# A change to a kernel

A Trainium2 kernel in raw Bass. Each change is traced through the code before it is run; then its result is given, and at the end why.

## The inputs

From the reference program:

~~~python
kernel_name = 'mk_vit_tower_cls_d1_tok_img768_r4_64a31e'
~~~

The reference program's inputs, by name, type and shape:

~~~text
x: float32 [4, 3, 512, 192]
cls_tok: float32 [1, 1, 192]
L0_tok_freq_bands: float32 [6]
L0_tok_W: float32 [192, 6912]
L0_attn_Wq: float32 [192, 64]
L0_attn_Wk: float32 [192, 64]
L0_attn_Wv: float32 [192, 192]
L0_attn_Wf: float32 [192, 64]
L0_attn_bf: float32 [64]
L0_attn_Wo: float32 [192, 192]
L0_attn_gamma: float32 [192]
L0_attn_beta: float32 [192]
L0_ffn_router_w: float32 [192, 8]
L0_ffn_w_gate: float32 [8, 192, 192]
L0_ffn_w_up: float32 [8, 192, 192]
L0_ffn_w_down: float32 [8, 192, 192]
L0_ffn_ws_gate: float32 [192, 768]
L0_ffn_ws_up: float32 [192, 768]
L0_ffn_ws_down: float32 [768, 192]
L0_ffn_sg_w: float32 [192, 1]
L0_ffn_sg_b: float32 [1]
~~~

## The kernel

This version passes the check below. Parts that the changes do not touch are left out, as marked.

~~~python
from contextlib import ExitStack
import numpy as np
import concourse.bass as bass
from concourse import mybir
F32 = mybir.dt.float32
F32R = mybir.dt.float32r
I32 = mybir.dt.int32
ALU = mybir.AluOpType
ACT = mybir.ActivationFunctionType
AX_X = mybir.AxisListType.X
P = 128
B = 4
C3 = 3
T = 512
D = 192
DB = D - P
NF = 6
M = 64
NE = 8
HS = 768
HID = HS + NE * D
NC = HID // P
NCS = HS // P
NT = T // P
J = C3 * D
JC = J // P
NG = 2 * JC + 1
SLOTS = 3
CLS = 2
NR = NE + 2
GLO = 32
GR = GLO + NE + 1
PIECES = 6
PC = NC // PIECES
LNS = 14
MAGIC = 1.5 * 2.0 ** 23
RSQRT_SEED = float(0x5F3759DF)
TWO_PI = float(np.float32(2.0 * np.pi))
HALF_PI = float(np.float32(0.5 * np.pi))
LN_EPS = 1e-5
DEN_EPS = 1e-6
MAX_ODDS = float(np.float32(1e6) - np.float32(1.0))
CLIP = 20.0
FAR = 1e30
TB0, G0, U0, M0, DN0, A0, A1, A2 = 0, 0, 1, 2, 3, 5, 6, 7
AT_X1, AT_QKV, AT_V23, AT_SCORES, AT_AV, AT_X2 = 2, 3, 4, 8, 9, 12
TK_WO, TK_X3, TK_LG, TK_GT = 1, 3, 4, 6
LT_WO, LT_X3, LT_LG = 13, 16, 17
AT_AHEAD = (13, 15)
CR = 6
ROUND_BANKS = ((A1, A0, A2), (A1, A0, A2), (G0, U0, A1))
UM = 16
AV_BANK, WO_BANK = (A2, A1), (A1, A0)
PACK = {}
for name_, cols_ in (("ident", P), ("causal", P), ("qk_a", 2 * M), ("qk_b", 2 * M), ("ff_a", 2 * M), ("ff_b", 2 * M),
                     ("v_a", D), ("v_b", D), ("neg_bf", 1), ("gb_a", 2), ("gb_b", 2), ("wr", 2 * NR), ("sgb", 1),
                     ("pick", NE + 1), ("rank", NE), ("o_a", D), ("o_b", D)):
    PACK[name_] = (sum(n for _, n in PACK.values()), cols_)
PACKED = sum(n for _, n in PACK.values())
def build(nc, xT, wT, freqs, cls_tok, packed, wgu, wd, out):
    with ExitStack() as ctx:
        def sb(name, shape, dt=F32):
            return ctx.enter_context(nc.sbuf_tensor(name, shape, dt))
        def sem(name):
            return ctx.enter_context(nc.semaphore(name))
        w_tok = sb("w_tok", [P, NG, 2 * 3, D])
        wa_hi = sb("wa_hi", [P, NC, 2, P], F32R)
        wa_lo = sb("wa_lo", [P, NC, 2, P], F32R)
        wb = sb("wb", [P, NC, 2, P], F32R)
        w_down = sb("w_down", [P, NC, D])
        pack = sb("pack", [P, PACKED])
        def part(name, lo=0, hi=P):
            c0, n = PACK[name]
            return pack[lo:hi, c0:c0 + n]
        wqk_a, wff_a, wv_a, wo_a, gb_a = (part(n) for n in ("qk_a", "ff_a", "v_a", "o_a", "gb_a"))
        wqk_b, wff_b, wv_b, wo_b = (part(n, DB, P) for n in ("qk_b", "ff_b", "v_b", "o_b"))
        gb_b, neg_bf, sgb = part("gb_b", 0, DB), part("neg_bf"), part("sgb")
        ident, causal, pick_raw = part("ident"), part("causal"), part("pick", 0, GR)
        rank = part("rank")
        wr_raw = part("wr").rearrange("p (h n) -> p h n", h=2)
        wra_hi, wra_lo, wrb = (sb(n, [P, NR], F32R) for n in ("wra_hi", "wra_lo", "wrb"))
        f_col = sb("f_col", [P, NF + 3])
        qk_scale, p_sign = sb("qk_scale", [P, 1]), sb("p_sign", [P, 1])
        half_pi, warm = sb("half_pi", [P, 1]), sb("warm", [P, 1])
        pick = sb("pick", [GR, NE + 1, P // 2], F32R)
        one = sb("one", [P, 1])
        with nc.sbuf_tensor("x", [P, JC + 1, T], F32) as x:
            pass
        last = sb("last", [P, JC + 1, T], F32R)
        feat = sb("feat", [P, SLOTS, 6, T])
        h, h2 = sb("h", [P, NT, D]), sb("h2", [P, NT, D])
        xn = sb("xn", [P, NT, D + DB])
        xt_a = sb("xt_a", [P, T])
# ... lines 94 to 118 left out
        ps = ctx.enter_context(nc.psum_tensor("ps", [P, 8, 512], F32))
        R_E, R_PHI, R_S, R_P, R_C, R_QK, R_K = range(7)
# ... lines 121 to 123 left out
        F_S, F_T, F_H = 0, 2, 3
        names = """w_small f_in wgu_raw wdown_in cls_in split_hi split_done router_split consts_ok
            n_raw n_ready r_raw r_ready sin_ready tok_group
            h_ready ln_step xn_ready xpose1 xta_ready xtb_ready qk_psum f_psum v01_psum v23_psum v_ready
            e_ready ee_ready odds_ready oddsc_ready s_ready scan_ready c_ready p_ready phi_ready
            qk_ready k_in at_psum at_diag at_rest state_psum state_ready av_psum den_ready rden_ready hh_ready hn_ready
            xpose2 nta_ready ntb_ready wo_psum h2_ready xn2_ready xpose3 xh_ready xl_ready
            lg_psum top_step dz_ready ez_ready gt_step gt_psum gate_ready
            g_psum u_psum m_psum silu_ready t_ready hid_ready down_ready out_ready out_dma
            gc_psum umc_psum siluc_ready tc_ready hidc_ready downc_ready outc_ready clsout_dma"""
        S = {n: sem(n) for n in names.split()}
        (w_small, f_in, wgu_raw, wdown_in, cls_in, split_hi, split_done, router_split, consts_ok,
         n_raw, n_ready, r_raw, r_ready, sin_ready, tok_group,
         h_ready, ln_step, xn_ready, xpose1, xta_ready, xtb_ready, qk_psum, f_psum, v01_psum, v23_psum, v_ready,
         e_ready, ee_ready, odds_ready, oddsc_ready, s_ready, scan_ready, c_ready, p_ready, phi_ready,
         qk_ready, k_in, at_psum, at_diag, at_rest, state_psum, state_ready, av_psum, den_ready, rden_ready, hh_ready, hn_ready,
         xpose2, nta_ready, ntb_ready, wo_psum, h2_ready, xn2_ready, xpose3, xh_ready, xl_ready,
         lg_psum, top_step, dz_ready, ez_ready, gt_step, gt_psum, gate_ready,
         g_psum, u_psum, m_psum, silu_ready, t_ready, hid_ready, down_ready, out_ready, out_dma,
         gc_psum, umc_psum, siluc_ready, tc_ready, hidc_ready, downc_ready, outc_ready, clsout_dma) = (S[n] for n in names.split())
        wt_in = [sem(f"wt_in{k}") for k in range(NG)]
        xc_in = [sem(f"xc_in{k}") for k in range(JC + 1)]
        def width(a):
            cls = a == 0
            return (CLS, CLS, 1) if cls else (T, P, NT)
        def tiles(a):
            if a == 0:
                return h_c, h2_c, xn_c, xhc_a, xlc_a, xhc_b, xlc_b, gatec_t
            if a == B:
                return h, h, xn, last[:, 0, :], last[:, 1, :], last[:, 2, :], last[0:DB, 3, :], last[0:GR, 4, :]
            return h, h2, xn, xh_a, xl_a, xh_b, xl_b, gate_t
        def score_place(j):
            return ((A2, 0), (A1, 0), (A0, 0), (A0, 2 * P))[j]
        def x_block(k):
            return k // 2 if k < 2 * JC else JC
        def x_parts(k):
            return 16 if k < 2 * JC else 32
        def f_index(k, i):
            return 3 * (k % 2) + i if k < 2 * JC else NF + i
        block = ctx.enter_context(nc.Block())
        @block.sync
        def _(sp):
            def load_x(b, k):
                sem_ = xc_in[k]
                if k < JC:
                    sp.dma_start(x[:, k, :], xT[b, k * P:(k + 1) * P, :]).then_inc(sem_, 16)
                else:
                    for half in range(2):
                        sp.dma_start(x[half * DB:(half + 1) * DB, k, :], xT[b, JC * P:J, :]).then_inc(sem_, 16)
            def load_wt(k):
                if k < 2 * JC:
                    j0 = (k // 2) * P
                    src = wT[j0:j0 + P, :, :].rearrange("j (c q i) o -> j c q (i o)", c=2, q=2)[:, :, k % 2, :]
                    sp.dma_start(w_tok[:, k, :, :].rearrange("p (c i) o -> p c (i o)", c=2), src).then_inc(wt_in[k], 16)
                else:
                    for half in range(2):
                        src = wT[JC * P:J, :, :].rearrange("j (c f) o -> j c f o", f=2)[:, :, half, :]
                        sp.dma_start(w_tok[half * DB:(half + 1) * DB, k, :, :], src).then_inc(wt_in[k], 16)
            for half in range(2):
                sp.dma_start(f_col[half * DB:(half + 1) * DB, :],
                             freqs[half:half + 1, :].to_broadcast([DB, NF + 3])).then_inc(f_in, 16)
            load_x(0, 0)
            load_wt(0)
            sp.dma_start(h_c[:, 0, :], cls_tok[0:1, :].to_broadcast([CLS, D])).then_inc(cls_in, 16)
            load_wt(1)
            sp.dma_start(pack[:, :], packed).then_inc(w_small, 16)
            def load_piece(p):
                if p >= 1:
                    sp.wait_ge(split_done, 2 * p)
                cut = slice(PC * p, PC * (p + 1))
                sp.dma_start(h2[:, :, :].rearrange("p a b -> p (a b)"),
                             wgu[0:P, cut, :].rearrange("k c n -> k (c n)")).then_inc(wgu_raw, 16)
                for half in range(2):
                    sp.dma_start(xn[half * DB:(half + 1) * DB, :, :].rearrange("p a b -> p (a b)")[:, 0:PC * 2 * P],
                                 wgu[P:D, cut, :].rearrange("k c n -> k (c n)")).then_inc(wgu_raw, 16)
            for k in range(2, NG):
                if k % 2 == 0:
                    load_x(0, x_block(k))
                load_wt(k)
            for p in range(PIECES):
                load_piece(p)
            sp.dma_start(w_down[:, :, :], wd.rearrange("(c p) d -> p c d", p=P)).then_inc(wdown_in, 16)
            def next_x(a):
                sp.wait_ge(r_ready, NG * (a + 1))
                for k in range(JC + 1):
                    load_x(a + 1, k)
            def store(b):
                sp.wait_ge(out_ready, b + 1)
                sp.dma_start(out[b, 1:T + 1, :].rearrange("(i p) d -> p i d", p=P), tiles(b + 1)[1][:, :, :]).then_inc(out_dma, 16)
            next_x(0)
            next_x(1)
            store(0)
            for a in range(2, B - 1):
                next_x(a)
                store(a - 1)
            store(B - 2)
            sp.wait_ge(outc_ready, NC // CR)
            for b in range(B):
                sp.dma_start(out[b, 0:1, :], h2_c[0:1, 0, :]).then_inc(clsout_dma, 16)
            store(B - 1)
            sp.wait_ge(out_dma, 16 * B)
            sp.wait_ge(clsout_dma, 16 * B)
        @block.gpsimd
        def _(pool):
            def rounds(a, k):
                q = NG * a + k
                if not (q < SLOTS):
                    pool.wait_ge(tok_group, q - SLOTS + 1)
                if a >= 2 and k == SLOTS - 1:
                    pool.wait_ge(down_ready, NC * (a - 1))
                if a == 0 and k == 0:
                    pool.wait_ge(f_in, 32)
                pool.wait_ge(xc_in[x_block(k)], x_parts(k) * (a + 1))
                for i in range(3):
                    fi = f_index(k, i)
                    ins = pool.tensor_scalar(feat[:, k % SLOTS, i, :], x[:, x_block(k), :], f_col[:, fi:fi + 1],
                                             MAGIC, ALU.mult, ALU.add)
                ins.then_inc(n_raw, 1)
                pool.wait_ge(n_raw, q + 1)
                pool.tensor_scalar(feat[:, k % SLOTS, 0:3, :], feat[:, k % SLOTS, 0:3, :], -MAGIC, 1.0,
                                   ALU.add, ALU.mult).then_inc(n_ready, 1)
            for a in range(B):
                for k in range(NG):
                    rounds(a, k)
        @block.scalar
        def _(act):
            def sines(a, k, halves=(0, 1)):
                q = NG * a + k
                if 0 in halves:
                    act.wait_ge(r_ready, q + 1)
                    act.activation(feat[:, k % SLOTS, 0:3, :], feat[:, k % SLOTS, 0:3, :], ACT.Sin,
                                   scale=TWO_PI).then_inc(sin_ready, 1)
                if 1 in halves:
                    act.activation(feat[:, k % SLOTS, 3:6, :], feat[:, k % SLOTS, 3:6, :], ACT.Sin,
                                   bias=half_pi[:, :], scale=-TWO_PI).then_inc(sin_ready, 1)
            def take_h(b):
                act.wait_ge(tok_group, NG * (b + 1))
                act.wait_ge(h2_ready, b + 1)
                for i in range(2):
                    ins = act.activation(h[:, 2 * i:2 * i + 2, :].rearrange("p a b -> p (a b)"),
                                         ps[:, TB0 + i, 0:2 * D], ACT.Copy)
                ins.then_inc(h_ready, 1)
            def attn1(a):
                W, TP, nt = width(a)
                act.wait_ge(xpose1, a + 1)
                act.activation(xt_a[:, 0:W], ps[:, A0, 0:W], ACT.Copy).then_inc(xta_ready, 1)
            def take_v(a, i):
                W, TP, nt = width(a)
# ... lines 272 to 276 left out
                ins = act.activation(v[0:TP, 2 * i:2 * i + n, 0:D],
                                     ps[0:TP, (A1, A0)[i], 0:n * D].rearrange("p (t d) -> p t d", d=D), ACT.Copy)
                if nt == 1 or i == 1:
                    ins.then_inc(v_ready, 1)
            def odds(a):
                W, TP, nt = width(a)
                act.wait_ge(f_psum, a + 1)
                act.activation(r[:, R_S, 0:W], ps[:, A0, 0:W], ACT.Exp, bias=neg_bf[:, :],
                               scale=-1.0).then_inc(odds_ready, 1)
                act.wait_ge(e_ready, a + 1)
                act.activation(r[:, R_E, 0:W], r[:, R_E, 0:W], ACT.Exp).then_inc(ee_ready, 1)
            def log_odds(a):
                W, TP, nt = width(a)
                act.wait_ge(oddsc_ready, a + 1)
                act.activation(r[:, R_S, 0:W], r[:, R_S, 0:W], ACT.Ln, bias=one[:, :], scale=1.0).then_inc(s_ready, 1)
            def powers(a):
                W, TP, nt = width(a)
                act.wait_ge(c_ready, a + 1)
                act.activation(r[:, R_P, 0:W], r[:, R_C, 0:W], ACT.Exp, scale=p_sign[:, :]).then_inc(p_ready, 1)
            def move_k(a):
                W, TP, nt = width(a)
                act.wait_ge(qk_ready, a + 1)
                act.dma_start(r[0:M, R_K, 0:W], r[M:P, R_QK, 0:W]).then_inc(k_in, 16)
            def attn2(a):
                take_v(a, 0)
                odds(a)
                if a >= 1:
                    take_v(a, 1)
                log_odds(a)
                powers(a)
                move_k(a)
            def attn3(a):
                act.wait_ge(at_diag, a + 1)
                for j in range(NT - 1):
                    bank, c0 = score_place(j)
                    ins = act.activation(at[:, j, P:T - P * j], ps[:, bank, c0 + P:c0 + T - P * j], ACT.Copy)
                ins.then_inc(at_rest, 1)
            def attn6(a):
                W, TP, nt = width(a)
                act.wait_ge(xpose2, a + 1)
                act.activation(xt_a[:, 0:W], ps[:, A0, 0:W], ACT.Identity, bias=gb_a[:, 1:2],
                               scale=gb_a[:, 0:1]).then_inc(nta_ready, 1)
            def attn8(a):
                W, TP, nt = width(a)
                _, _, _, xh_a_, _, xh_b_, _, _ = tiles(a)
                act.wait_ge(xpose3, a + 1)
                act.activation(xh_a_[:, 0:W], ps[:, A2, 0:W], ACT.Copy)
                act.activation(xh_b_[:, 0:W], ps[:, A1, 0:W], ACT.Copy).then_inc(xh_ready, 1)
            def router(a):
                W, TP, nt = width(a)
                act.wait_ge(dz_ready, a + 1)
                act.activation(ez[0:TP, 0:nt, :], dz[0:TP, 0:nt, :], ACT.Exp).then_inc(ez_ready, 1)
            def gates(a):
                W, TP, nt = width(a)
                gate_ = tiles(a)[-1]
                act.wait_ge(gt_psum, a + 1)
                act.activation(gate_[:, 0:W], ps[0:GR, A2, 0:W], ACT.Copy).then_inc(gate_ready, 1)
            def silu(f, c):
                q = NC * f + c
                act.wait_ge(g_psum, q + 1)
                if c >= 2:
                    act.wait_ge(t_ready, q - 1)
                act.activation(fr[:, F_S + c % 2, :], ps[:, G0, :], ACT.Silu).then_inc(silu_ready, 1)
            def cls_silu(n):
                act.wait_ge(gc_psum, n + 1)
                if n >= 1:
                    act.wait_ge(tc_ready, n)
                act.activation(act_c[:, 0, :], ps[:, ROUND_BANKS[n][0], 0:CR * CLS], ACT.Silu).then_inc(siluc_ready, 1)
            def split_hi_piece(p):
                act.wait_ge(wgu_raw, 48 * (p + 1))
                cut = slice(PC * p, PC * (p + 1))
                act.activation(wa_hi[:, cut, :, :].rearrange("p c t n -> p (c t n)"),
                               h2[:, :, :].rearrange("p a b -> p (a b)"), ACT.Copy).then_inc(split_hi, 1)
                act.activation(wb[:, cut, :, :].rearrange("p c t n -> p (c t n)"),
                               xn[:, :, :].rearrange("p a b -> p (a b)")[:, 0:PC * 2 * P], ACT.Copy).then_inc(split_hi, 1)
            act.wait_ge(consts_ok, 1)
            act.activation(warm[:, :], half_pi[:, :], ACT.Sin)
            sines(0, 0)
            sines(0, 1)
            sines(0, 2)
            attn1(0)
            sines(0, 3)
            act.wait_ge(consts_ok, 2)
            attn2(0)
            sines(0, 4)
            split_hi_piece(0)
            sines(0, 5)
            attn6(0)
            split_hi_piece(1)
            sines(0, 6)
            split_hi_piece(2)
            sines(0, 7)
            attn8(0)
            split_hi_piece(3)
            sines(0, 8)
            router(0)
            split_hi_piece(4)
            gates(0)
            split_hi_piece(5)
            take_h(0)
            sines(1, 0)
            sines(1, 1)
            sines(1, 2)
            attn1(1)
            sines(1, 3)
            odds(1)
            take_v(1, 0)
            sines(1, 4)
            take_v(1, 1)
            log_odds(1)
            powers(1)
            move_k(1)
            sines(1, 5)
            attn3(1)
            sines(1, 6)
            sines(1, 7)
            attn6(1)
            sines(1, 8)
            attn8(1)
            router(1)
            gates(1)
            take_h(1)
            cls_silu(0)
            for a in range(2, B + 1):
                for c in range(NC):
                    silu(a - 2, c)
                    if c == AT_X1:
                        attn1(a)
                    if c == AT_QKV:
                        odds(a)
                        take_v(a, 0)
                    if c == AT_V23:
                        log_odds(a)
                        take_v(a, 1)
                    if c == AT_V23 + 1:
                        powers(a)
                    if c == AT_V23 + 2:
                        move_k(a)
                    if c == AT_SCORES:
                        attn3(a)
                    if c == AT_X2:
                        attn6(a)
                    if a < B and c >= NC - 4:
                        sines(a, (c - NC + 4) // 2, [c % 2])
                    if a == B and c == LT_X3:
                        attn8(B)
                if a == B:
                    break
                for k in range(NG):
                    if 2 <= k + 1 < NG:
                        sines(a, k + 1)
                    if k == TK_X3:
                        attn8(a)
                    if k == TK_LG:
                        router(a)
                    if k == TK_GT:
                        gates(a)
                take_h(a)
                if a == 2:
                    cls_silu(1)
            cls_silu(2)
            router(B)
            gates(B)
            for c in range(NC):
                silu(B - 1, c)
        @block.vector
        def _(dve):
            def layernorm(src, dst, a, which, TP, nt, done, twice=False, parts=(0, 1, 2)):
                n0 = (3 * a + which) * LNS
                step = [0 if 0 in parts else 2]
                def next_(ins):
                    step[0] += 1
                    ins.then_inc(ln_step, 1)
                    dve.wait_ge(ln_step, n0 + step[0])
# ... lines 451 to 466 left out
                if 2 in parts:
# ... lines 468 to 473 left out
                    ins.then_inc(done, 1)
            def remainders(a, k):
                q = NG * a + k
                s = k % SLOTS
                dve.wait_ge(n_ready, q + 1)
                for i in range(3):
                    fi = f_index(k, i)
                    ins = dve.scalar_tensor_tensor(feat[:, s, i, :], x[:, x_block(k), :], f_col[:, fi:fi + 1],
                                                   feat[:, s, i, :], ALU.mult, ALU.subtract)
                ins.then_inc(r_raw, 1)
                dve.wait_ge(r_raw, q + 1)
                dve.tensor_scalar(feat[:, s, 3:6, :].bitcast(I32), feat[:, s, 0:3, :].bitcast(I32), 0x7FFFFFFF, None,
                                  ALU.bitwise_and).then_inc(r_ready, 1)
            def attn0(a, parts=(0, 1, 2)):
                W, TP, nt = width(a)
                h_, _, xn_ = tiles(a)[:3]
                if a == 0:
                    dve.wait_ge(cls_in, 16)
                elif 0 in parts:
                    dve.wait_ge(h_ready, a)
                    dve.wait_ge(xpose3, a)
                layernorm(h_, xn_, a, 0, TP, nt, xn_ready, parts=parts)
            def attn1(a):
                W, TP, nt = width(a)
                dve.wait_ge(xpose1, a + 1)
                dve.tensor_copy(xt_b[:, 0:W], ps[0:DB, A1, 0:W]).then_inc(xtb_ready, 1)
            def negatives(a):
                W, TP, nt = width(a)
                dve.wait_ge(qk_psum, a + 1)
                dve.tensor_scalar(r[:, R_E, 0:W], ps[:, A2, 0:W], 0.0, None, ALU.min).then_inc(e_ready, 1)
            def clip_odds(a):
                W, TP, nt = width(a)
                dve.wait_ge(odds_ready, a + 1)
                dve.tensor_scalar(r[:, R_S, 0:W], r[:, R_S, 0:W], MAX_ODDS, None, ALU.min).then_inc(oddsc_ready, 1)
                dve.wait_ge(ee_ready, a + 1)
                dve.scalar_tensor_tensor(r[:, R_PHI, 0:W], ps[:, A2, 0:W], 0.0, r[:, R_E, 0:W],
                                         ALU.max, ALU.add).then_inc(phi_ready, 1)
            def running_sum(a):
# ... lines 512 to 519 left out
            def weigh_qk(a):
                W, TP, nt = width(a)
                dve.wait_ge(p_ready, a + 1)
                dve.wait_ge(phi_ready, a + 1)
                dve.scalar_tensor_tensor(r[:, R_QK, 0:W], r[:, R_PHI, 0:W], qk_scale[:, 0:1], r[:, R_P, 0:W],
                                         ALU.mult, ALU.mult).then_inc(qk_ready, 1)
            def attn2(a):
                negatives(a)
                clip_odds(a)
                running_sum(a)
                weigh_qk(a)
            def attn3(a):
                W, TP, nt = width(a)
                dve.wait_ge(at_psum, a + 1)
                for j in range(nt):
                    bank, c0 = score_place(j)
                    ins = dve.tensor_tensor(at[0:TP, j, 0:TP], ps[0:TP, bank, c0:c0 + TP], causal[0:TP, 0:TP],
                                            ALU.mult)
                ins.then_inc(at_diag, 1)
            def make_state():
                dve.wait_ge(state_psum, 1)
                dve.tensor_scalar(state[:, :], ps[0:M, A1, 0:D + 1], r[0:M, R_K, 0:1], None,
                                  ALU.mult).then_inc(state_ready, 1)
            def divide(a):
# ... lines 544 to 560 left out
            def norm_heads(a, parts=(0, 1, 2)):
                W, TP, nt = width(a)
                xn_ = tiles(a)[2]
                layernorm(xn_, xn_, a, 1, TP, nt, hn_ready, parts=parts)
            def attn5(a):
                divide(a)
                norm_heads(a)
            def attn6(a):
                W, TP, nt = width(a)
                dve.wait_ge(xpose2, a + 1)
                dve.tensor_scalar(xt_b[:, 0:W], ps[0:DB, A2, 0:W], gb_b[:, 0:1], gb_b[:, 1:2], ALU.mult,
                                  ALU.add).then_inc(ntb_ready, 1)
            def attn7(a, parts=(0, 1, 2)):
                W, TP, nt = width(a)
                h_, h2_, xn_ = tiles(a)[:3]
                dve.wait_ge(wo_psum, a + 1)
                if 2 <= a < B:
                    dve.wait_ge(out_dma, 16 * (a - 1))
                n = min(2, nt)
                for i in range((nt + 1) // 2):
                    ins = dve.tensor_tensor(
                        h2_[0:TP, 2 * i:2 * i + n, :], h_[0:TP, 2 * i:2 * i + n, :],
                        ps[0:TP, WO_BANK[i], 0:n * D].rearrange("p (t d) -> p t d", d=D), ALU.add)
                ins.then_inc(h2_ready, 1)
                dve.wait_ge(h2_ready, a + 1)
                norm_rest(a, parts)
            def norm_rest(a, parts):
                W, TP, nt = width(a)
                _, h2_, xn_ = tiles(a)[:3]
                layernorm(h2_, xn_, a, 2, TP, nt, xn2_ready, twice=True, parts=parts)
            def attn8(a):
                W, TP, nt = width(a)
                _, _, _, xh_a_, xl_a_, xh_b_, xl_b_, _ = tiles(a)
                dve.wait_ge(xh_ready, a + 1)
                dve.tensor_tensor(xl_a_[:, 0:W], ps[:, A2, 0:W], xh_a_[:, 0:W].bitcast(F32), ALU.subtract)
                dve.tensor_tensor(xl_b_[:, 0:W], ps[0:DB, A1, 0:W], xh_b_[0:DB, 0:W].bitcast(F32),
                                  ALU.subtract).then_inc(xl_ready, 1)
            TOPS = 12
            def router(a):
                W, TP, nt = width(a)
                step = [0]
                def next_(ins):
                    step[0] += 1
                    ins.then_inc(top_step, 1)
                    dve.wait_ge(top_step, TOPS * a + step[0])
                L, L2, K = lg[0:TP, 0:nt, 0:NE], lg2[0:TP, 0:nt, :], key[0:TP, 0:nt, :]
                ranks = rank[0:TP, :].unsqueeze(1).to_broadcast([TP, nt, NE])
                def wide(t):
                    return t.unsqueeze(2).to_broadcast([TP, nt, NE])
                dve.wait_ge(lg_psum, a + 1)
                next_(dve.tensor_copy(lg[0:TP, 0:nt, :], ps[0:TP, A0, 0:16 * nt].rearrange(
                    "p (t n) -> p t n", n=16)[:, :, 0:NE + 1]))
                for row, (src, oh) in enumerate(((L, oh1[0:TP, 0:nt, :]), (L2, oh2[0:TP, 0:nt, :]))):
                    best, at_ = top[0:TP, 2 * row, 0:nt], top[0:TP, 2 * row + 1, 0:nt]
                    next_(dve.tensor_reduce(best, src, AX_X, ALU.max))
                    next_(dve.tensor_tensor(K, src, wide(best), ALU.is_equal))
                    next_(dve.tensor_tensor(K, K, ranks, ALU.mult))
                    next_(dve.tensor_reduce(at_, K, AX_X, ALU.max))
                    next_(dve.tensor_tensor(oh, K, wide(at_), ALU.is_equal))
                    if row == 0:
                        next_(dve.scalar_tensor_tensor(L2, oh, -FAR, L, ALU.mult, ALU.add))
                assert step[0] == TOPS
                dve.tensor_tensor(dz[0:TP, 0:nt, 0], top[0:TP, 2, 0:nt], top[0:TP, 0, 0:nt], ALU.subtract)
                dve.tensor_scalar(dz[0:TP, 0:nt, 1], lg[0:TP, 0:nt, NE], sgb[0:TP, 0:1], -1.0, ALU.add,
                                  ALU.mult).then_inc(dz_ready, 1)
                dve.wait_ge(ez_ready, a + 1)
                gstep = [0]
                def gnext(ins):
                    gstep[0] += 1
                    ins.then_inc(gt_step, 1)
                    dve.wait_ge(gt_step, 8 * a + gstep[0])
                e, iz_ = ez[0:TP, 0:nt, :], iz[0:TP, 0:nt, :]
                gnext(dve.tensor_scalar(iz_, e, 1.0, None, ALU.add))
                gnext(dve.reciprocal(iz_, iz_))
                dve.tensor_tensor(ga[0:TP, 0:nt, 1], e[:, :, 0], iz_[:, :, 0], ALU.mult)
                gnext(dve.tensor_scalar(ga[0:TP, 0:nt, 2], iz_[:, :, 1], -1.0, 1.0, ALU.mult, ALU.add))
                dve.tensor_tensor(ga[0:TP, 0:nt, 0], iz_[:, :, 0], ga[0:TP, 0:nt, 2], ALU.mult)
                gnext(dve.tensor_tensor(ga[0:TP, 0:nt, 1], ga[0:TP, 0:nt, 1], ga[0:TP, 0:nt, 2], ALU.mult))
                dve.tensor_tensor(oh1[0:TP, 0:nt, :], oh1[0:TP, 0:nt, :], wide(ga[0:TP, 0:nt, 0]), ALU.mult)
                gnext(dve.tensor_tensor(oh2[0:TP, 0:nt, :], oh2[0:TP, 0:nt, :], wide(ga[0:TP, 0:nt, 1]), ALU.mult))
                dve.tensor_tensor(gm[0:TP, 0:nt, 0:NE], oh1[0:TP, 0:nt, :], oh2[0:TP, 0:nt, :], ALU.add)
                gnext(dve.tensor_copy(gm[0:TP, 0:nt, NE], iz_[:, :, 1]))
                gnext(dve.tensor_copy(gm_hi[0:TP, 0:nt, :], gm[0:TP, 0:nt, :]))
                dve.tensor_copy(gt[0:TP, 0:nt, 0:NE + 1], gm_hi[0:TP, 0:nt, :].bitcast(F32))
                gnext(dve.tensor_tensor(gt[0:TP, 0:nt, GLO:GR], gm[0:TP, 0:nt, :], gm_hi[0:TP, 0:nt, :].bitcast(F32),
                                        ALU.subtract))
                assert gstep[0] == 8
            def hidden(f, c):
# ... lines 649 to 652 left out
                if c >= 1:
                    dve.wait_ge(hid_ready, q)
                dve.tensor_tensor(t_, S_, ps[:, U0, :], ALU.mult).then_inc(t_ready, 1)
                dve.wait_ge(t_ready, q + 1)
                dve.wait_ge(m_psum, q + 1)
# ... lines 658 to 660 left out
            def cls_hidden(n):
                um = ps[:, ROUND_BANKS[n][1], :]
                dve.wait_ge(umc_psum, n + 1)
                dve.wait_ge(siluc_ready, n + 1)
                dve.tensor_tensor(act_c[:, 1, :], act_c[:, 0, :], um[:, 0:CR * CLS], ALU.mult).then_inc(tc_ready, 1)
                dve.wait_ge(tc_ready, n + 1)
                dve.tensor_tensor(act_c[:, 2, :], act_c[:, 1, :], um[:, UM:UM + CR * CLS],
                                  ALU.mult).then_inc(hidc_ready, 1)
            def cls_finish(n):
                dve.wait_ge(downc_ready, n + 1)
                dve.tensor_tensor(h2_c[:, 0, :], h2_c[:, 0, :], ps[0:CLS, ROUND_BANKS[n][2], 0:D],
                                  ALU.add).then_inc(outc_ready, 1)
            def finish(f):
                dve.wait_ge(down_ready, NC * (f + 1))
                h2_ = tiles(f + 1)[1]
                for i in range(2):
                    ins = dve.tensor_tensor(
                        h2_[:, 2 * i:2 * i + 2, :], h2_[:, 2 * i:2 * i + 2, :],
                        ps[:, DN0 + i, 0:2 * D].rearrange("p (t d) -> p t d", d=D), ALU.add)
                ins.then_inc(out_ready, 1)
            def split_piece(p):
                cut = slice(PC * p, PC * (p + 1))
                dve.wait_ge(split_hi, 2 * p + 2)
                dve.tensor_tensor(wa_lo[:, cut, :, :].rearrange("p c t n -> p (c t n)"),
                                  h2[:, :, :].rearrange("p a b -> p (a b)"),
                                  wa_hi[:, cut, :, :].rearrange("p c t n -> p (c t n)").bitcast(F32),
                                  ALU.subtract).then_inc(split_done, 1)
                low = wb[DB:P, cut, :, :].rearrange("p c t n -> p (c t n)")
                dve.tensor_tensor(low, xn[DB:P, :, :].rearrange("p a b -> p (a b)")[:, 0:PC * 2 * P], low.bitcast(F32),
                                  ALU.subtract).then_inc(split_done, 1)
            dve.memset(half_pi[:, :], HALF_PI).then_inc(consts_ok, 1)
            dve.memset(one[:, :], 1.0)
            dve.memset(v[:, :, D:D + 1], 1.0)
            dve.memset(gt[:, :, :], 0.0)
            dve.memset(qk_scale[0:M, :], float(M) ** -0.5)
            dve.memset(qk_scale[M:P, :], 1.0)
            dve.memset(p_sign[0:M, :], -1.0)
            dve.memset(p_sign[M:P, :], 1.0)
            remainders(0, 0)
            remainders(0, 1)
            attn0(0)
            dve.wait_ge(w_small, 16)
            dve.tensor_scalar(neg_bf, neg_bf, -1.0, None, ALU.mult)
            dve.tensor_copy(pick[:, :, :], pick_raw.unsqueeze(2).to_broadcast([GR, NE + 1, P // 2])).then_inc(consts_ok, 1)
            remainders(0, 2)
            attn1(0)
            dve.tensor_copy(wra_hi[:, :], wr_raw[:, 0, :])
            dve.tensor_copy(wrb[:, :], wr_raw[:, 1, :]).then_inc(router_split, 1)
            dve.wait_ge(router_split, 1)
            dve.tensor_tensor(wra_lo[:, :], wr_raw[:, 0, :], wra_hi[:, :].bitcast(F32), ALU.subtract)
            dve.tensor_tensor(wrb[DB:P, :], wr_raw[DB:P, 1, :], wrb[DB:P, :].bitcast(F32),
                              ALU.subtract).then_inc(router_split, 1)
            remainders(0, 3)
            attn2(0)
            remainders(0, 4)
            attn3(0)
            make_state()
            attn5(0)
            split_piece(0)
            remainders(0, 5)
            attn6(0)
            split_piece(1)
            remainders(0, 6)
            attn7(0)
            split_piece(2)
            remainders(0, 7)
            attn8(0)
            split_piece(3)
            remainders(0, 8)
            router(0)
            split_piece(4)
            remainders(1, 0)
            split_piece(5)
            remainders(1, 1)
            dve.wait_ge(split_done, 2 * PIECES)
            attn0(1)
            remainders(1, 2)
            attn1(1)
            remainders(1, 3)
            negatives(1)
            clip_odds(1)
            remainders(1, 4)
            running_sum(1)
            weigh_qk(1)
            remainders(1, 5)
            attn3(1)
            remainders(1, 6)
            attn5(1)
            remainders(1, 7)
            attn6(1)
            remainders(1, 8)
            attn7(1)
            attn8(1)
            router(1)
            attn0(2, [0])
            cls_hidden(0)
            for a in range(2, B + 1):
                if a > 2:
                    attn0(a, [0])
                if a == 3:
                    cls_hidden(1)
                for c in range(NC):
                    hidden(a - 2, c)
                    if c == 0:
                        attn0(a, [1])
                    if c == 1:
                        attn0(a, [2])
                        if a < B:
                            cls_finish(a - 2)
                    if c == AT_X1:
                        attn1(a)
                    if c == AT_QKV:
                        negatives(a)
                    if c == AT_V23:
                        clip_odds(a)
                    if c == AT_V23 + 1:
# ... lines 777 to 788 left out
                    if a < B and c in AT_AHEAD:
                        remainders(a, AT_AHEAD.index(c))
                    if a == B and c == LT_WO:
                        attn7(B, [0])
# ... lines 793 to 799 left out
                for k in range(NG):
                    if k + 2 < NG:
                        remainders(a, k + 2)
                    if k == TK_WO:
                        attn7(a)
# ... lines 805 to 815 left out
        def _(pe):
            def project(a, k):
# ... lines 818 to 833 left out
                ins.then_inc(tok_group, 1)
            def attn1(a):
                W, TP, nt = width(a)
                xn_ = tiles(a)[2]
                pe.wait_ge(xn_ready, a + 1)
                for i in range(nt):
                    pe.transpose(ps[:, A0, i * P:i * P + TP], xn_[0:TP, i, 0:P], ident[0:TP, 0:TP])
                for i in range(nt):
                    ins = pe.transpose(ps[0:DB, A1, i * P:i * P + TP], xn_[0:TP, i, P:D], ident[0:TP, 0:TP])
                ins.then_inc(xpose1, 1)
            def values(a, first):
                W, TP, nt = width(a)
                for i in range(first, min(first + 2, nt)):
                    o = ps[0:TP, (A1, A0)[i // 2], (i % 2) * D:(i % 2 + 1) * D]
                    pe.matmul(o, xt_a[:, i * P:i * P + TP], wv_a[:, :], start=True, stop=False)
                    ins = pe.matmul(o, xt_b[:, i * P:i * P + TP], wv_b[:, :], start=False, stop=True)
                ins.then_inc((v01_psum, v23_psum)[first // 2], 1)
            def attn2(a):
                W, TP, nt = width(a)
                pe.wait_ge(xta_ready, a + 1)
                pe.wait_ge(xtb_ready, a + 1)
                def pair(bank, wa, wb_):
                    pe.matmul(ps[:, bank, 0:W], wa, xt_a[:, 0:W], start=True, stop=False)
                    return pe.matmul(ps[:, bank, 0:W], wb_, xt_b[:, 0:W],
                                     start=False, stop=True)
                pair(A0, wff_a, wff_b).then_inc(f_psum, 1)
                if a >= 1:
                    pe.wait_ge(gate_ready, a)
                pair(A2, wqk_a, wqk_b).then_inc(qk_psum, 1)
                values(a, 0)
            def attn2b(a):
                pe.wait_ge(odds_ready, a + 1)
                values(a, 2)
            def attn3(a):
                W, TP, nt = width(a)
                pe.wait_ge(k_in, 16 * (a + 1))
                pe.wait_ge(qk_ready, a + 1)
                pe.wait_ge(v_ready, a + 1)
                for j in range(nt):
                    bank, c0 = score_place(j)
                    ins = pe.matmul(ps[0:TP, bank, c0:c0 + W - P * j], r[0:M, R_K, j * P:j * P + TP],
                                    r[0:M, R_QK, j * P:W], start=True, stop=True)
                ins.then_inc(at_psum, 1)
            def attn5(a):
                W, TP, nt = width(a)
                if a == 0:
                    pe.matmul(ps[0:M, A1, 0:D + 1], causal[0:1, 0:M], v[0:1, 0, :], start=True,
                              stop=True).then_inc(state_psum, 1)
                pe.wait_ge(at_diag, a + 1)
                if a >= 1:
                    pe.wait_ge(at_rest, a)
                    pe.wait_ge(state_ready, 1)
                for i in range(nt):
                    o = ps[0:TP, AV_BANK[i // 2], (i % 2) * (D + 1):(i % 2 + 1) * (D + 1)]
                    if a >= 1:
                        pe.matmul(o, r[0:M, R_QK, i * P:(i + 1) * P], state[:, :], start=(i % 2 == 0), stop=False,
                                  skip_group_check=True)
                    for j in range(i + 1):
                        ins = pe.matmul(o, at[0:TP, j, (i - j) * P:(i - j) * P + TP], v[0:TP, j, :],
                                        start=(nt == 1), stop=(j == i), skip_group_check=True)
                ins.then_inc(av_psum, 1)
            def attn6(a):
                W, TP, nt = width(a)
                xn_ = tiles(a)[2]
                pe.wait_ge(hn_ready, a + 1)
                for i in range(nt):
                    pe.transpose(ps[:, A0, i * P:i * P + TP], xn_[0:TP, i, 0:P], ident[0:TP, 0:TP])
                for i in range(nt):
                    ins = pe.transpose(ps[0:DB, A2, i * P:i * P + TP], xn_[0:TP, i, P:D], ident[0:TP, 0:TP])
                ins.then_inc(xpose2, 1)
            def attn7(a):
                W, TP, nt = width(a)
                pe.wait_ge(nta_ready, a + 1)
                pe.wait_ge(ntb_ready, a + 1)
                for i in range(nt):
                    o = ps[0:TP, WO_BANK[i // 2], (i % 2) * D:(i % 2 + 1) * D]
                    pe.matmul(o, xt_a[:, i * P:i * P + TP], wo_a[:, :], start=True, stop=False)
                    ins = pe.matmul(o, xt_b[:, i * P:i * P + TP], wo_b[:, :], start=False, stop=True)
                ins.then_inc(wo_psum, 1)
            def attn8(a):
                W, TP, nt = width(a)
                xn_ = tiles(a)[2]
                pe.wait_ge(xn2_ready, a + 1)
                for i in range(nt):
                    pe.transpose(ps[:, A2, i * P:i * P + TP], xn_[0:TP, i, 0:P], ident[0:TP, 0:TP])
                for i in range(nt):
                    ins = pe.transpose(ps[:, A1, i * P:i * P + TP], xn_[0:TP, i, P:D + DB], ident[0:TP, 0:TP])
                ins.then_inc(xpose3, 1)
            def router(a):
                W, TP, nt = width(a)
                _, _, _, xh_a_, xl_a_, xh_b_, xl_b_, _ = tiles(a)
                pe.wait_ge(xh_ready, a + 1)
                pe.wait_ge(xl_ready, a + 1)
                for i in range(nt):
                    o, c = ps[0:TP, A0, 16 * i:16 * i + NR], slice(i * P, i * P + TP)
                    pe.matmul(o, xh_a_[:, c], wra_hi[:, :], start=True, stop=False)
                    pe.matmul(o, xh_a_[:, c], wra_lo[:, :], start=False, stop=False)
                    pe.matmul(o, xl_a_[:, c], wra_hi[:, :], start=False, stop=False)
                    pe.matmul(o, xh_b_[:, c], wrb[:, :], start=False, stop=False)
                    ins = pe.matmul(o, xl_b_[:, c], wrb[0:DB, :], start=False, stop=True)
                ins.then_inc(lg_psum, 1)
            def gates(a):
                W, TP, nt = width(a)
                pe.wait_ge(gt_step, 8 * (a + 1))
                for i in range(nt):
                    ins = pe.transpose(ps[0:GR, A2, i * P:i * P + TP], gt[0:TP, i, :], ident[0:TP, 0:TP])
                ins.then_inc(gt_psum, 1)
            def product(o, c, i, xh, xl, yh, yl):
                pe.matmul(o, wa_hi[:, c, i, :], xh, start=True, stop=False)
                pe.matmul(o, wa_lo[:, c, i, :], xh, start=False, stop=False)
                pe.matmul(o, wa_hi[:, c, i, :], xl, start=False, stop=False)
                pe.matmul(o, wb[:, c, i, :], yh, start=False, stop=False)
                return pe.matmul(o, wb[0:DB, c, i, :], yl, start=False, stop=True)
            def unit_gates(o, c, gate_):
                e0 = NE if c < NCS else (c - NCS) * P // D
                e1 = NE if c < NCS else ((c - NCS) * P + P - 1) // D
                sel = (pick[:, e0, 0:1].to_broadcast([GR, P]) if e0 == e1 else
                       pick[:, e0:e0 + 2, :].rearrange("k e m -> k (e m)"))
                return pe.matmul(o, sel, gate_, start=True, stop=True)
            def up(f, c):
                q = NC * f + c
                _, _, _, *operands, gate_ = tiles(f + 1)
                operands = [x_[:, :] for x_ in operands]
                for i, (bank, done, read) in enumerate(((G0, g_psum, silu_ready), (U0, u_psum, t_ready))):
                    if q >= 1:
                        pe.wait_ge(read, q)
                    product(ps[:, bank, :], c, i, *operands).then_inc(done, 1)
                if q >= 1:
                    pe.wait_ge(hid_ready, q)
                unit_gates(ps[:, M0, :], c, gate_[:, :]).then_inc(m_psum, 1)
            def down(f, c):
                q = NC * f + c
                pe.wait_ge(hid_ready, q + 1)
                if c == 0 and f >= 1:
                    pe.wait_ge(out_ready, f)
                for t in range(NT):
                    ins = pe.matmul(ps[:, DN0 + t // 2, (t % 2) * D:(t % 2 + 1) * D],
                                    fr[:, F_H + c % 3, t * P:(t + 1) * P], w_down[:, c, :],
                                    start=(c == 0 and t % 2 == 0), stop=(c == NC - 1), skip_group_check=True)
                ins.then_inc(down_ready, 1)
            def ffn_step(f, c):
                if c < NC:
                    up(f, c)
                if c >= 1:
                    down(f, c - 1)
            def cls_up(n):
                g_bank, um_bank, _ = ROUND_BANKS[n]
                operands = [x_[:, :] for x_ in (xhc_a, xlc_a, xhc_b, xlc_b)]
                for j in range(CR):
                    ins = product(ps[:, g_bank, CLS * j:CLS * (j + 1)], CR * n + j, 0, *operands)
                ins.then_inc(gc_psum, 1)
                for j in range(CR):
                    product(ps[:, um_bank, CLS * j:CLS * (j + 1)], CR * n + j, 1, *operands)
                for j in range(CR):
                    ins = unit_gates(ps[:, um_bank, UM + CLS * j:UM + CLS * (j + 1)], CR * n + j, gatec_t[:, :])
                ins.then_inc(umc_psum, 1)
            def cls_down(n):
                pe.wait_ge(hidc_ready, n + 1)
                for j in range(CR):
                    ins = pe.matmul(ps[0:CLS, ROUND_BANKS[n][2], 0:D], act_c[:, 2, CLS * j:CLS * (j + 1)],
                                    w_down[:, CR * n + j, :], start=(j == 0), stop=(j == CR - 1))
                ins.then_inc(downc_ready, 1)
            project(0, 0)
            project(0, 1)
            pe.wait_ge(w_small, 16)
            attn1(0)
            project(0, 2)
            pe.wait_ge(consts_ok, 2)
            attn2(0)
            project(0, 3)
            attn3(0)
            attn5(0)
            project(0, 4)
            attn6(0)
            project(0, 5)
            attn7(0)
            project(0, 6)
            attn8(0)
            project(0, 7)
            pe.wait_ge(router_split, 2)
            router(0)
            project(0, 8)
            gates(0)
            project(1, 0)
            attn1(1)
            project(1, 1)
            attn2(1)
            project(1, 2)
            attn2b(1)
            project(1, 3)
            attn3(1)
            project(1, 4)
            attn5(1)
            project(1, 5)
            attn6(1)
            project(1, 6)
            attn7(1)
            project(1, 7)
            attn8(1)
            project(1, 8)
            router(1)
            pe.wait_ge(split_done, 2 * PIECES)
            pe.wait_ge(wdown_in, 16)
            gates(1)
            cls_up(0)
            for a in range(2, B + 1):
                pe.wait_ge(h_ready, a)
                pe.wait_ge(gate_ready, a)
                for c in range(NC + 1):
                    if c < NC:
                        up(a - 2, c)
                    if c == 1 and a < B:
                        cls_down(a - 2)
                    if c == AT_X1:
                        attn1(a)
                    if c == AT_QKV:
                        if a < B:
                            pe.wait_ge(outc_ready, a - 1)
                        attn2(a)
                    if c == AT_V23:
                        attn2b(a)
                    if c == AT_SCORES:
                        attn3(a)
                    if c == AT_AV:
                        attn5(a)
                    if c == AT_X2:
                        attn6(a)
                    if a == B and c == LT_WO:
                        attn7(B)
                    if a == B and c == LT_X3:
                        attn8(B)
                    if a == B and c == LT_LG:
                        router(B)
                    if c >= 1:
                        down(a - 2, c - 1)
                if a == B:
                    break
                for k in range(NG):
                    if k == TK_WO:
                        attn7(a)
                    if k == TK_X3:
                        attn8(a)
                    if k == TK_LG:
                        router(a)
                    if k == TK_GT:
                        gates(a)
                    project(a, k)
                if a == 2:
                    cls_up(1)
            pe.wait_ge(silu_ready, NC * (B - 1))
            pe.wait_ge(t_ready, NC * (B - 1))
            cls_up(2)
            gates(B)
            cls_down(2)
            pe.wait_ge(gate_ready, B + 1)
            pe.wait_ge(siluc_ready, 3)
            for c in range(NC + 1):
                ffn_step(B - 1, c)
def kernel(x, cls_tok, L0_tok_freq_bands, L0_tok_W, L0_attn_Wq, L0_attn_Wk, L0_attn_Wv, L0_attn_Wf, L0_attn_bf,
# ... lines 1093 to 1096 left out
    def experts(w):
        return np.asarray(w).transpose(1, 0, 2).reshape(D, NE * D)
# ... lines 1099 to 1101 left out
    def put(name, rows, lo=0):
        c0, n = PACK[name]
        rows = np.asarray(rows)
        packed[lo:lo + rows.shape[0], c0:c0 + n] = rows
    qk = np.concatenate([np.asarray(L0_attn_Wq), np.asarray(L0_attn_Wk)], axis=1)
    ff = np.tile(np.asarray(L0_attn_Wf), (1, 2))
# ... lines 1108 to 1110 left out
    put("neg_bf", np.tile(np.asarray(L0_attn_bf), 2).reshape(P, 1))
# ... lines 1112 to 1124 left out
    arrays = {
# ... lines 1126 to 1130 left out
        "wgu": np.stack([gate.reshape(D, NC, P), up.reshape(D, NC, P)], axis=2).reshape(D, NC, 2 * P),
        "wd": np.concatenate([np.asarray(L0_ffn_ws_down), np.asarray(L0_ffn_w_down).reshape(NE * D, D)], axis=0),
    }
    arrays = {n: np.ascontiguousarray(a) for n, a in arrays.items()}
    nc = bacc.Bacc("TRN2", target_bir_lowering=False, num_devices=1)
    args = [nc.dram_tensor(f"in_{n}", a.shape, mybir.dt.from_np(a.dtype), kind="ExternalInput").ap()
            for n, a in arrays.items()]
    out = nc.dram_tensor("out", (B, T + 1, D), F32, kind="ExternalOutput").ap()
# ... lines 1139 to 1142 left out
~~~

## The check

Each version is built for the chip and then run in the instruction-level simulator with its race detector on. The run must end, and the outputs must be finite and agree with the reference within bounds. A version can fail by a data race, a semaphore race, a deadlock, NaN or inf, wrong values, a read of memory that it has not written, or a refusal by the build. The simulator fills memory that was never written with NaN and refuses most reads of bytes that still belong to an earlier tile.

## Change 1, to the kernel above

~~~diff
--- before.py
+++ after.py
@@ -48,7 +48,7 @@
 LT_WO, LT_X3, LT_LG = 13, 16, 17
 AT_AHEAD = (13, 15)
 CR = 6
-ROUND_BANKS = ((A1, A0, A2), (A1, A0, A2), (G0, U0, A1))
+ROUND_BANKS = ((A1, DN0, A2), (A1, DN0, A2), (G0, U0, A1))
 UM = 16
 AV_BANK, WO_BANK = (A2, A1), (A1, A0)
 PACK = {}
@@ -200,9 +200,6 @@
                 if k % 2 == 0:
                     load_x(0, x_block(k))
                 load_wt(k)
-            for p in range(PIECES):
-                load_piece(p)
-            sp.dma_start(w_down[:, :, :], wd.rearrange("(c p) d -> p c d", p=P)).then_inc(wdown_in, 16)
             def next_x(a):
                 sp.wait_ge(r_ready, NG * (a + 1))
                 for k in range(JC + 1):
@@ -210,7 +207,11 @@
             def store(b):
                 sp.wait_ge(out_ready, b + 1)
                 sp.dma_start(out[b, 1:T + 1, :].rearrange("(i p) d -> p i d", p=P), tiles(b + 1)[1][:, :, :]).then_inc(out_dma, 16)
-            next_x(0)
+            for p in range(PIECES):
+                if p == 4:
+                    next_x(0)
+                load_piece(p)
+            sp.dma_start(w_down[:, :, :], wd.rearrange("(c p) d -> p c d", p=P)).then_inc(wdown_in, 16)
             next_x(1)
             store(0)
             for a in range(2, B - 1):
@@ -354,28 +355,28 @@
             sines(0, 0)
             sines(0, 1)
             sines(0, 2)
+            sines(0, 3)
             attn1(0)
-            sines(0, 3)
+            sines(0, 4)
             act.wait_ge(consts_ok, 2)
             attn2(0)
-            sines(0, 4)
+            sines(0, 5)
             split_hi_piece(0)
-            sines(0, 5)
+            sines(0, 6)
             attn6(0)
             split_hi_piece(1)
-            sines(0, 6)
+            sines(0, 7)
             split_hi_piece(2)
-            sines(0, 7)
+            sines(0, 8)
             attn8(0)
             split_hi_piece(3)
-            sines(0, 8)
+            sines(1, 0)
             router(0)
             split_hi_piece(4)
+            sines(1, 1)
             gates(0)
+            take_h(0)
             split_hi_piece(5)
-            take_h(0)
-            sines(1, 0)
-            sines(1, 1)
             sines(1, 2)
             attn1(1)
             sines(1, 3)
@@ -393,10 +394,10 @@
             attn6(1)
             sines(1, 8)
             attn8(1)
+            take_h(1)
             router(1)
+            cls_silu(0)
             gates(1)
-            take_h(1)
-            cls_silu(0)
             for a in range(2, B + 1):
                 for c in range(NC):
                     silu(a - 2, c)
@@ -703,7 +704,6 @@
             dve.tensor_scalar(neg_bf, neg_bf, -1.0, None, ALU.mult)
             dve.tensor_copy(pick[:, :, :], pick_raw.unsqueeze(2).to_broadcast([GR, NE + 1, P // 2])).then_inc(consts_ok, 1)
             remainders(0, 2)
-            attn1(0)
             dve.tensor_copy(wra_hi[:, :], wr_raw[:, 0, :])
             dve.tensor_copy(wrb[:, :], wr_raw[:, 1, :]).then_inc(router_split, 1)
             dve.wait_ge(router_split, 1)
@@ -711,27 +711,28 @@
             dve.tensor_tensor(wrb[DB:P, :], wr_raw[DB:P, 1, :], wrb[DB:P, :].bitcast(F32),
                               ALU.subtract).then_inc(router_split, 1)
             remainders(0, 3)
+            attn1(0)
+            remainders(0, 4)
             attn2(0)
-            remainders(0, 4)
+            remainders(0, 5)
+            split_piece(0)
             attn3(0)
             make_state()
             attn5(0)
-            split_piece(0)
-            remainders(0, 5)
+            remainders(0, 6)
             attn6(0)
             split_piece(1)
-            remainders(0, 6)
+            remainders(0, 7)
             attn7(0)
             split_piece(2)
-            remainders(0, 7)
+            remainders(0, 8)
             attn8(0)
             split_piece(3)
-            remainders(0, 8)
+            remainders(1, 0)
             router(0)
             split_piece(4)
-            remainders(1, 0)
+            remainders(1, 1)
             split_piece(5)
-            remainders(1, 1)
             dve.wait_ge(split_done, 2 * PIECES)
             attn0(1)
             remainders(1, 2)
@@ -960,6 +961,8 @@
                     product(ps[:, bank, :], c, i, *operands).then_inc(done, 1)
                 if q >= 1:
                     pe.wait_ge(hid_ready, q)
+                if c == 0:
+                    pe.wait_ge(gate_ready, f + 2)
                 unit_gates(ps[:, M0, :], c, gate_[:, :]).then_inc(m_psum, 1)
             def down(f, c):
                 q = NC * f + c
@@ -1034,11 +1037,10 @@
             router(1)
             pe.wait_ge(split_done, 2 * PIECES)
             pe.wait_ge(wdown_in, 16)
+            cls_up(0)
             gates(1)
-            cls_up(0)
             for a in range(2, B + 1):
                 pe.wait_ge(h_ready, a)
-                pe.wait_ge(gate_ready, a)
                 for c in range(NC + 1):
                     if c < NC:
                         up(a - 2, c)
~~~

### Trace

1. The diff, hunk by hunk.
   - `ROUND_BANKS` rounds 0 and 1: the up/gate bank goes from A0 (5) to DN0 (3).
   - SP: `next_x(0)` moves between pieces 3 and 4 (`x`, `xc_in`, `wgu_raw`).
   - ACT: sines run one group earlier; `take_h(0)` precedes `split_hi_piece(5)`; `take_h(1)` precedes `router(1)`; `cls_silu(0)` precedes `gates(1)`.
   - DVE: remainders run earlier, `attn1(0)` later, and `split_piece(0)` comes before `attn3(0)`.
   - PE: `up` gains `gate_ready >= f + 2` at c=0; `cls_up(0)` precedes `gates(1)`; the loop's `gate_ready` wait is removed.

2. Can the earlier groups form a cycle? Here NG=9. Pool group q waits `tok_group >= q-2`. `remainders(0,3)` needs 1 and `(0,4)` needs 2; PE issues projects 0 and 1 before `attn1(0)`. `(0,5)` needs 3 and follows DVE `attn2(0)`, fed by PE after project 2. `(0,6)` needs 4: project 3 stands before PE `attn3(0)`. `(0,7)` needs 5, with project 4 before `attn6(0)`. `(0,8)` needs 6, with project 5 before `attn7(0)`. `(1,0)` needs 7, with project 6 before `attn8(0)`. `(1,1)` needs 8, with project 7 before `router(0)`. `(1,2)` needs 9, with project 8 before `gates(0)`. Each producer precedes the dependent PE work. The same waits protect the three `feat` slots.

3. Can ACT and DVE block each other? ACT `sines(0,3)` before `attn1(0)` needs `r_ready` 4, given before DVE `attn1(0)`. `sines(0,4)` is supplied before DVE `attn2(0)`. `split_piece(0)` waits `split_hi` 2, given after ACT `sines(0,5)`; `remainders(0,5)` is earlier on DVE. ACT does not need `attn3(0)` for that piece. ACT `sines(1,0)` before `router(0)` is fed by DVE before its router. ACT `sines(1,1)` needs DVE `router(0)` and `split_piece(4)`, which need only ACT `router(0)` and hi piece 4, both earlier. No cycle.

4. SP at p=4: `r_ready >= 9` comes from `remainders(0,8)`, which needs splits 0 to 2 only, loaded by then. It also follows every Pool and DVE read of image 0 in `x`. Piece 4 then waits `split_done` 8, and piece 5 waits 10 from split 4. `remainders(1,1)` sits before split 5, and its x is already loaded. The 48-count steps of `wgu_raw` remain separated by `split_done`.

5. Is `take_h` too early? It waits `tok_group` 9 or 18 and `h2_ready` 1 or 2. It writes `h`, while weight staging uses `h2` and `xn`. For b=1, `attn7(1)` has read `h` before `h2_ready` 2. ACT `router(1)` follows, and `take_h(1)` needs nothing from it.

6. `cls_up(0)` before `gates(1)`: bank A1 held the transpose, but PE `router(1)` waits `xh_ready` and `xl_ready`, so both readers have finished. The logits in A0 may still be read by DVE; the new bank 3 avoids them. `gatec_t` is covered by `gate_ready >= 1` in `attn2(1)`. `cls_silu(0)` waits on `gc_psum`, which PE gives before `gates(1)`; the latter needs DVE `router(1)`, whose `ez_ready` comes earlier on ACT. This closes without a cycle.

7. Does DN0 lose class values? At a=2, c=1, PE runs `cls_down(0)`, waiting `hidc_ready` 1, before `down(0,0)` writes bank 3. That increment follows both DVE reads. The round's products use columns 0..11 and 16..27. The later t=0 `start=True` clears the bank bits, so t=1 overwrites columns 192..383.

8. Does `cls_up(1)` overwrite token sums in DN0? It runs after `project(2,8)` without an `out_ready` wait. `finish(0)` is the reader; its call is in an omitted part of the DVE loop, so its exact place is unprinted. If it precedes the k loop, `gt_step >= 24` in PE `gates(2)` comes from later work on DVE's strict FIFO, as the Trainium skill's tensor-engine page describes. The printed lines show no contrary placement. Afterwards `hidc_ready` 2 precedes `down(1,0)`.

9. Removed gate wait: `up(0,0)` writes banks 0 and 1 after `h_ready` 2, then waits `gate_ready` 2 before reading `gate_t`. The counts for f=1,2,3 are 3,4,5, and gates total 5. At c=1 `cls_down` writes A2 only after that wait, so ACT's gate read has ended. `cls_up(2)` keeps banks 0 and 1 and its waits.

10. The riskiest access is `cls_up(1)` into DN0; the `gt_step` chain closes it provided `finish(0)` stands before `router(2)`. The other new orders close on printed waits. The forecast is a pass.

Verdict before the run: it passes the check (chance of passing: 87 in 100).

### Result

The version passed the check.

## Why change 1 passed

A near version deadlocked:

~~~text
DeadlockException: Deadlock detected!
simulate(): machine quiescent with 33 timeline(s) still parked — deadlock:
  core 0 I-1097: parked on SemWait { wait: SyncWait { sync_type: semaphore, id: 110, ant_name: Some("n_ready"), wait_mode: sem_ge_imm, wait_value: Some(10), wait_reg: None }, receive_overhead_ns: 7 }
  core 0 I-197: parked on SemWait { wait: SyncWait { sync_type: semaphore, id: 189, ant_name: Some("xc_in0"), wait_mode: sem_ge_imm, wait_value: Some(32), wait_reg: None }, receive_overhead_ns: 35 }
[cut]
~~~

From that version to this one:

~~~diff
--- before.py
+++ after.py
@@ -201,7 +201,4 @@
                     load_x(0, x_block(k))
                 load_wt(k)
-            for p in range(PIECES):
-                load_piece(p)
-            sp.dma_start(w_down[:, :, :], wd.rearrange("(c p) d -> p c d", p=P)).then_inc(wdown_in, 16)
             def next_x(a):
                 sp.wait_ge(r_ready, NG * (a + 1))
@@ -211,5 +208,9 @@
                 sp.wait_ge(out_ready, b + 1)
                 sp.dma_start(out[b, 1:T + 1, :].rearrange("(i p) d -> p i d", p=P), tiles(b + 1)[1][:, :, :]).then_inc(out_dma, 16)
-            next_x(0)
+            for p in range(PIECES):
+                if p == 4:
+                    next_x(0)
+                load_piece(p)
+            sp.dma_start(w_down[:, :, :], wd.rearrange("(c p) d -> p c d", p=P)).then_inc(wdown_in, 16)
             next_x(1)
             store(0)
~~~

The easiest place to break is the SP queue around piece 4. Change 1 puts DVE's `remainders(1, 0)` ahead of `router(0)` and `split_piece(4)`. `load_piece(5)` waits `split_done >= 10`, which needs `split_piece(4)`.

`remainders(1, 0)` waits `n_ready >= 10`. Pool gives that only after `xc_in0 >= 32`, from the first load of `next_x(0)`. The lines `if p == 4:` / `next_x(0)` issue that load before the wait for 10. Their own wait, `r_ready >= 9`, is met by `remainders(0, 8)`, which needs splits 0 to 2 only.

The near version loads all six pieces before `next_x(0)`. I-1097 parked on `n_ready` 10 fits DVE in `remainders(1, 0)`. I-197 parked on `xc_in0` 32 fits Pool in `rounds(1, 0)`. SP is then likely parked on `split_done` 10, in the cut part. The cycle is SP, Pool, DVE, SP.

In the kernel before change 1, the old SP order was safe because `split_piece(4)` preceded `remainders(1, 0)`. The rule comes from the code: each queue issues in order, so a load must not stand behind a wait that its own consumer releases only after it has waited for that load.

On a chip. No chip run of this version is shown, and a pass in the simulator leaves that open.

The trace in hindsight. The forecast was right. Step 4 decided it: it placed `next_x(0)` after `r_ready` 9 and before piece 5's wait for 10, though it did not spell out the cycle that the other order makes. Step 2 covered only the `tok_group` side of the same Pool groups.



Step 8 rested on the unprinted place of `finish(0)`. The pass settles for the checker that `cls_up(1)` does not disturb the token sums in DN0. It also settles there the doubts about the removed gate wait and the earlier `cls_up(0)`.

To carry over. When a consumer's work on a new image moves ahead of the step that frees a staging buffer, check that the image's load does not stand, on its issuing queue, behind a wait for that freeing step.
